# A change to a kernel

A Trainium2 kernel in raw Bass. Each change is traced through the code before it is run; then its result is given, and at the end why.

## The inputs

The reference program's inputs, by name, type and shape:

~~~text
x: float32 [32, 128, 128]
ctx_1024: float32 [32, 128, 128]
L0_xattn_Wq: float32 [128, 128]
L0_xattn_bq: float32 [128]
L0_xattn_Wk: float32 [128, 128]
L0_xattn_bk: float32 [128]
L0_xattn_Wv: float32 [128, 128]
L0_xattn_bv: float32 [128]
L0_xattn_Wo: float32 [128, 128]
L0_xattn_bo: float32 [128]
L0_ffn_conf_w: float32 [8, 128]
L0_ffn_conf_b: float32 [8]
L0_ffn_gate_w: float32 [8, 512, 128]
L0_ffn_up_w: float32 [8, 512, 128]
L0_ffn_down_w: float32 [8, 128, 512]
L0_ffn_wealth: float32 [8]
~~~

## The kernel

This version passes the check below. Parts that the changes do not touch are left out, as marked.

~~~python
import math
from contextlib import ExitStack
import concourse.bass as bass
from concourse import mybir
ALU = mybir.AluOpType
ACT = mybir.ActivationFunctionType
AX_X = mybir.AxisListType.X
F32 = mybir.dt.float32
F16 = mybir.dt.float16
BF16 = mybir.dt.bfloat16
U32 = mybir.dt.uint32
I32 = mybir.dt.int32
# ... lines 13 to 18 left out
def attention_moe_kernel(nc, x_tok, ctx_t, qk_pack, vo_pack, bias_pack, w_pack, out_tok):
    L, NB, D = x_tok.shape
    E, _, I3 = w_pack.shape
    I = I3 // 3
    H, HD = 16, D // 16
    UB = 4
    UNITS = NB // UB
# ... lines 26 to 33 left out
    TOP = 2
# ... lines 35 to 38 left out
    ROW = D + 2
    BLOCKS = (NT * TOP + E * (P - 1)) // P
# ... lines 41 to 44 left out
    FULL = (FULL_UNITS * UT * TOP - E * (TT - 1)) // TT
# ... lines 46 to 56 left out
    assert L == P and D == P and E == UNITS and HD == 8 and L == 2 * CH
    with ExitStack() as ctx:
# ... lines 59 to 116 left out
        x2hat_both = sb("x2hat", [P, 2, UB, P])
        x2hat = [x2hat_both[:, i] for i in range(2)]
# ... lines 119 to 125 left out
        hot = sb("hot", [P, TOP, UB, E])
        chosen = sb("chosen", [P, UB, E], BF16)
        chosen_sum = sb("chosen_sum", [P, E])
        before = sb("before", [P, E], BF16)
# ... lines 130 to 134 left out
        place = sb("place", [P, TOP, UB, E])
        rows_to = [sb(f"rows_to{i}", [P, TOP, UB], U32) for i in range(2)]
        pair_id = sb("pair_id", [P, UB, TOP], U32)
        unit_ids = sb("unit_ids", [P, UB, TOP], U32)
        unit_start = sb("unit_start", [P, UB, TOP], U32)
        token_rows = [sb(f"token_rows{i}", [P, UB, TOP, ROW]) for i in range(2)]
        row_halves = [rows[:].rearrange("p b s r -> p (b s r)").bitcast(F16).rearrange("p (b s r) -> p b s r", b=UB, s=TOP) for rows in token_rows]
        row_ids = [rows[:].rearrange("p b s r -> p (b s r)").bitcast(U32).rearrange("p (b s r) -> p b s r", b=UB, s=TOP) for rows in token_rows]
# ... lines 143 to 217 left out
        BACK = UB * TOP * P
        def back_of(flat):
            return flat.rearrange("p (b s d) -> p b s d", b=UB, s=TOP)
# ... lines 221 to 227 left out
        by_token = nc.dram_tensor("by_token", (NT * TOP, D), F32, kind="Internal").ap()
# ... lines 229 to 282 left out
        row_hi_done = sem("row_hi_done")
        row_lo_done = sem("row_lo_done")
        row_id_done = sem("row_id_done")
        id_next = sem("id_next")
# ... lines 287 to 344 left out
        def units(body, last_body):
            for u in range(UNITS - 1):
                body(u, u % 2)
            last_body(UNITS - 1, (UNITS - 1) % 2)
        DVE_OUTS = [2, 3, 4, 5, 6]
        HALVES = [slice(UNITS * UB - UB, UNITS * UB - UB // 2), slice(UNITS * UB - UB // 2, UNITS * UB)]
        def tiles(engine, step, ahead=0):
# ... lines 352 to 379 left out
        def tail_bank(u):
            return bank[4] if last(u) else bank[7]
        def first(u):
            return isinstance(u, int) and u == 0
        def last(u):
            return isinstance(u, int) and u == UNITS - 1
        @block.sync
        def _(sp):
# ... lines 388 to 437 left out
            def load_tile(i, k):
                if i == 0:
                    sp.wait_ge(full_table, FULL_TABLE)
                    for rows in dispatched:
                        sp.wait_ge(rows, 16 * UB * TOP * FULL_UNITS // 2)
                if i == FULL - 3:
                    pad()
                if i == FULL:
                    sp.wait_ge(padded, 16 * (E + 1))
                    sp.wait_ge(table, ROWS_AT)
                    for rows in dispatched:
                        sp.wait_ge(rows, 16 * NB * TOP // 2)
# ... lines 450 to 454 left out
                sp.dma_start_transpose(xgT[:, k, :, 0:size(i) * P], by_expert_halves[bass.ds(at, size(i) * P), 0:2 * D]).then_inc(xgT_loaded[k], 16)
                sp.dma_start(row_meta[:, i % METAS, 0:size(i)], by_expert[bass.ds(at, size(i) * P), D:D + 2].rearrange("(s p) r -> p s r", s=size(i))).then_inc(meta_loaded[i % METAS], 16)
# ... lines 457 to 463 left out
            def load_last(j):
                i = LAST + j
                at = row_of(i)
                sp.dma_start_transpose(last_xgT[j][:, :, 0:size(i) * P], by_expert_halves[bass.ds(at, size(i) * P), 0:2 * D]).then_inc(last_loaded[j], 16)
                sp.dma_start(last_meta[:, j, 0:size(i)], by_expert[bass.ds(at, size(i) * P), D:D + 2].rearrange("(s p) r -> p s r", s=size(i))).then_inc(last_loaded[j], 16)
# ... lines 469 to 474 left out
            back = by_token.rearrange("(u b t s) d -> u t b s d", u=UNITS, b=UB, s=TOP)
# ... lines 476 to 498 left out
        def _(pool):
            n_made = [0]
            def made(ins):
                ins.then_inc(const_made, 1)
                n_made[0] += 1
                pool.wait_ge(const_made, n_made[0])
            def rstd(mv_done, mv, ve, nm, ve_done, rs, rs_done, shift, shift_done, u):
                pool.wait_ge(mv_done, UB * (u + 1))
                pool.tensor_tensor(nm[:], zero[:], mv[:, :, 0], ALU.subtract).then_inc(ve_done, 1)
                pool.tensor_tensor(ve[:], mv[:, :, 1], eps[:], ALU.add).then_inc(ve_done, 1)
                pool.wait_ge(ve_done, 2 * u + 2)
                pool.tensor_tensor(rs[:], ve[:], minus_half[:], ALU.pow).then_inc(rs_done, 1)
                pool.wait_ge(rs_done, u + 1)
                pool.tensor_tensor(shift[:], nm[:], rs[:], ALU.mult).then_inc(shift_done, 1)
            def front(u):
                if u >= 1:
                    pool.wait_ge(xhat_done, UB * u)
                rstd(mv1_done, mv1, ve1, nm1, ve1_done, rstd1, rstd1_done, shift1, shift1_done, u)
            def tail(u):
                rstd(mv2_done, mv2, ve2, nm2, ve2_done, rstd2, rstd2_done, shift2, shift2_done, u)
            def tail_rows(u, par):
# ... lines 520 to 530 stand in the diff
                        scatter(u, b, s)
            def scatter(u, b, s):
# ... lines 533 to 555 stand in the diff
                    scatter(u - 2, 0, 1)
                    pool.wait_ge(x2T_copied, u)
                    scatter(u - 2, 1, 0)
                    pool.wait_ge(qk_done, 2 * (u + 2))
                    scatter(u - 2, 1, 1)
                    pool.wait_ge(lg_tanh, u)
# ... lines 562 to 573 stand in the diff
            made(pool.memset(eps[:], EPS))
            made(pool.memset(seed_bias[:], SEED_BIAS))
            made(pool.memset(half_one[:], 0.5))
            made(pool.memset(half_scale[:], 0.5 / WSCALE))
            made(pool.memset(zero[:], 0.0))
            made(pool.memset(forbid[:], 0.0))
            for half in range(2):
                rows = slice(half * CH, half * CH + CH)
                made(pool.affine_select(forbid[rows, :], forbid[rows, :], [[1, CH]], ALU.is_ge, LOWEST, base=0, channel_multiplier=-1))
            ones_h = ones[:, 0:H].rearrange("p (r j) -> p r j", r=RG)
            made(pool.affine_select(headsel[:], ones_h, [[-4 * HD, RG], [-HD, 4]], ALU.is_ge, 0.0, base=0, channel_multiplier=1))
            made(pool.affine_select(headsel[:], headsel[:], [[4 * HD, RG], [HD, 4]], ALU.is_ge, 0.0, base=HD - 1, channel_multiplier=-1))
            front(0)
            made(pool.iota(iota8[:], [[1, E]], base=0, channel_multiplier=0, allow_small_or_imprecise_dtypes=True))
            made(pool.memset(ones_b[:], 1.0))
            made(pool.memset(zero_b[:], 0.0))
            made(pool.tensor_copy(ident_b[:], ident[:]))
            made(pool.affine_select(earlier[:], ones_b[:], [[1, P]], ALU.is_gt, 0.0, base=0, channel_multiplier=-1))
            made(pool.iota(region[:], [[REGION, E]], base=0, channel_multiplier=0, allow_small_or_imprecise_dtypes=True))
            made(pool.iota(pair_id[:], [[TOP * L, UB], [1, TOP]], base=0, channel_multiplier=TOP))
            made(pool.iota(full_no[:], [[TB, FULL]], base=0, channel_multiplier=0, allow_small_or_imprecise_dtypes=True))
# ... lines 595 to 605 left out
            made(pool.memset(unit_ids[:], TOP * UT))
            made(pool.memset(unit_start[:], 0))
            made(pool.memset(pad_row[:], 0.0))
            made(pool.memset(pad_row[:, D + 1:D + 2], FAR))
            made(pool.tensor_copy(pad_row[:, D + 1:D + 2].bitcast(U32), pad_row[:, D + 1:D + 2]))
# ... lines 611 to 613 left out
                        least = stored_by(cut, k)
                        pool.memset(least_counts[:, g, k:k + 1], float(least)).then_inc(early_made, 1)
                        pool.memset(more_counts[:, g, k:k + 1], float(stored_by(TILES, k) - least)).then_inc(early_made, 1)
            def biases():
                n = [0]
                def part(ins):
                    ins.then_inc(bias_made, 1)
                    n[0] += 1
                    pool.wait_ge(bias_made, n[0])
                pool.wait_ge(bias_loaded, 16)
                lifted = bias_given[:, 0:QK].rearrange("p (m d) -> p m d", m=2)
                part(pool.tensor_tensor(lifted, lifted, ones[:].unsqueeze(1).to_broadcast([P, 2, P]), ALU.add))
                part(pool.memset(bias_rows[:], 0.0))
                part(pool.tensor_copy(bias_part[0], bias_given))
                part(pool.tensor_copy(bias_rows[0:1, :], bias_part[0][0:1, :]))
                part(pool.tensor_tensor(bias_rest, bias_given, bias_part[0], ALU.subtract))
                part(pool.tensor_copy(bias_part[1], bias_rest))
                part(pool.tensor_copy(bias_rows[32:33, :], bias_part[1][32:33, :]))
                part(pool.tensor_tensor(bias_rest, bias_rest, bias_part[1], ALU.subtract))
                part(pool.tensor_copy(bias_part[0], bias_rest))
# ... lines 634 to 644 stand in the diff
            def tile_step(i, k):
                pool.wait_ge(y_done, blocks(i + 1))
                for s in range(size(i)):
                    number = row_number[:, i % METAS, s, 1:2] if i < LAST else last_number[:, i - LAST, s, 1:2]
                    pool.indirect_dma_start(by_token, bass.IndirectOffsetOnAxis(ap=number, axis=0),
                                            y_sb[:, k, s, :], None, bounds_check=NT * TOP - 1,
                                            oob_is_err=False).then_inc(y_stored[k], 16)
                if i == 2:
                    tail_rows(UNITS - 1, (UNITS - 1) % 2)
                if 5 <= i < 5 + UB:
                    dispatch(UNITS - 1, [i - 5])
            tiles(pool, tile_step)
        @block.scalar
        def _(act):
            def weights(u, par, m):
                act.wait_ge(w_loaded[par][m], 16 * (u // 2) + 16)
                act.activation(w_both[:, u, 0, m * I:(m + 1) * I], w_raw[par][:, m, :], ACT.Copy, scale=WSCALE).then_inc(whi_done, 1)
            def norm(dst, u, rs, shift, done):
                for b in range(UB):
                    act.activation(dst[:, b, :], x_all[:, bass.ds(u * UB + b, 1), :].rearrange("p o d -> p (o d)"),
                                   ACT.Identity, bias=shift[:, b:b + 1], scale=rs[:, b:b + 1]).then_inc(done, 1)
            def front_norm(u):
                act.wait_ge(shift1_done, u + 1)
                if not first(u):
                    act.wait_ge(xT_ps, u)
                norm(xhat, u, rstd1, shift1, xhat_done)
            def tail_norm(u, par):
                act.wait_ge(shift2_done, u + 1)
                if u >= 2:
                    act.wait_ge(row_lo_done, TOP * (u - 1))
                norm(x2hat[par], u, rstd2, shift2, x2hat_done)
            def front_copy_x(u):
                act.wait_ge(xT_ps, u + 1)
                act.activation(xT[:], bank[0][:], ACT.Copy).then_inc(xT_copied, 1)
# ... lines 679 to 692 left out
            def front_keys(u, par, js):
# ... lines 694 to 696 left out
                for j in js:
                    act.activation(Kexp[par][:, :, j, :], kT[:].rearrange("p (c s) -> p c s", s=CH), ACT.Copy,
                                   scale=headmask[:, j:j + 1]).then_inc(kexp_done, 1)
            def z_seed(u):
                act.wait_ge(z_done, UB * (u + 1))
                if first(u):
# ... lines 703 to 711 left out
            def off_scores(u, b):
                act.wait_ge(scores_ps, UB * u + b + 1)
                if b >= 2 or not first(u):
                    act.wait_ge(av_done, UB * u + b - 1)
                act.activation(Pm_banks[b % 2][:, 2:RG, :], scores4[:, 2:RG, 0:2 * SPAN], ACT.Relu).then_inc(off_done, 1)
            def tail_x2(u, par):
                act.wait_ge(x2T_ps, u + 1)
                act.activation(x2T[:], tail_bank(u), ACT.Copy).then_inc(x2T_copied, 1)
            def tail_rows(u, par):
                act.wait_ge(x2hat_done, UB * (u + 1))
                if u >= 2:
                    act.wait_ge(dispatched[par], 16 * UB * TOP * (u // 2))
                act.activation(row_halves[par][:, :, :, 0:D], x2hat[par][:].unsqueeze(2).to_broadcast([P, UB, TOP, D]), ACT.Copy).then_inc(row_hi_done, 1)
# ... lines 725 to 727 left out
            def tail_tanh2(u):
                act.wait_ge(vdiff_done, u + 1)
                if not first(u):
                    act.wait_ge(weights_done, TOP * u)
                act.activation(vtanh[:], vdiff[:], ACT.Tanh, scale=0.5).then_inc(vtanh_done, 1)
            def tail_weights(u, par):
                act.wait_ge(vtanh_done, u + 1)
                for s, sign in enumerate((-1.0, 1.0)):
                    act.activation(token_rows[par][:, :, s, D], vtanh[:], ACT.Identity, bias=half_scale[:],
                                   scale=sign * 0.5 / WSCALE).then_inc(weights_done, 1)
            def body(u, par):
                if first(u):
                    off_scores(u, 0)
                for m in range(3):
                    weights(u, par, m)
                if not first(u):
                    off_scores(u, 0)
                if u + 1 < PLAIN:
                    front_neg(u + 1, 0)
                front_exp(u + 1, 0)
                front_norm(u + 1)
                off_scores(u, 1)
                front_keys(u + 1, 1 - par, range(2))
                front_copy_x(u + 1)
                if not first(u):
                    tail_norm(u - 1, 1 - par)
                off_scores(u, 2)
                if u + 1 < PLAIN:
                    front_neg(u + 1, 1)
                if not first(u):
                    tail_x2(u - 1, 1 - par)
                front_exp(u + 1, 1)
                z_seed(u)
                if not first(u):
                    tail_tanh1(u - 1)
                front_keys(u + 1, 1 - par, range(2, 4))
                off_scores(u, 3)
                z_series(u)
                if not first(u):
# ... lines 767 to 774 stand in the diff
                z_seed(u)
# ... lines 776 to 785 stand in the diff
            act.activation(exp_warm[:], ones[:, 0:1], ACT.Exp)
            front_norm(0)
            act.wait_ge(const_dve, 5)
            front_neg(0, 0)
            front_copy_x(0)
            front_exp(0, 0)
            front_neg(0, 1)
            front_exp(0, 1)
            front_keys(0, 0, range(1))
            units(body, last_body)
            def results(i, kk):
                act.wait_ge(y_ps, i + 1)
                if i < LAST:
                    act.wait_ge(meta_loaded[i % METAS], 16 * (i // METAS) + 16)
                else:
                    act.wait_ge(last_loaded[i - LAST], 32)
                if at_least(i, 4):
                    act.wait_ge(y_stored[kk], stored_before(i))
                for s in range(size(i)):
                    act.activation(y_sb[:, kk, s, :], bank[6 + kk % 2][:, s * P:(s + 1) * P], ACT.Copy,
# ... lines 806 to 813 left out
            def high(i, k, q):
# ... lines 815 to 818 left out
                act.activation(hid_hi[:, k % 2, slot, :], hid[:, slot, :], ACT.Copy).then_inc(hi_done, 1)
            def tile_step(i, k):
# ... lines 821 to 835 left out
                if i == 3:
                    tail_rows(UNITS - 1, (UNITS - 1) % 2)
# ... lines 838 to 844 left out
            def copy_out(u):
                act.wait_ge(sum_ps, u + 1)
                act.activation(x_all[:, u * UB:(u + 1) * UB, :].rearrange("p b d -> p (b d)"), bank[u], ACT.Copy).then_inc(act_out_done, 1)
# ... lines 848 to 861 left out
        def _(dve):
# ... lines 863 to 906 left out
            def front_z(u, par):
                if not first(u):
                    dve.wait_ge(o_done, u)
                for b in range(UB):
                    cols = slice(b * L, (b + 1) * L)
                    dve.tensor_tensor_scan(Z[:, cols], ones[:], qT[par][:, cols], 0.0, ALU.mult, ALU.subtract).then_inc(z_done, 1)
# ... lines 913 to 921 left out
            def mask_scores(u, b):
                dve.wait_ge(scores_ps, UB * u + b + 1)
                if b >= 2 or not first(u):
                    dve.wait_ge(av_done, UB * u + b - 1)
                dve.tensor_scalar(Pm_banks[b % 2][:, 0:2, :], scores4[:, 0:2, 0:2 * SPAN], 0.0, None, ALU.max).then_inc(diag_done, 1)
            def tail_o(u, par):
                dve.wait_ge(av_done, UB * (u + 1))
                dve.wait_ge(rz_done, u + 1)
                dve.tensor_tensor(oT[:], bank[6][:], Z[:], ALU.mult).then_inc(o_done, 1)
# ... lines 931 to 934 left out
            def tail_bids(u):
                dve.wait_ge(lg_tanh, u + 1)
                if first(u):
# ... lines 938 to 945 left out
                dve.tensor_tensor(vdiff[:], top[:, :, 1], top[:, :, 0], ALU.subtract).then_inc(vdiff_done, 1)
            def tail_choose(u):
# ... lines 948 to 952 left out
                        dve.wait_ge(router, step[0])
                for b in range(UB):
                    done(dve.max_index(topi[:, b, :], top[:, b, :], bids[:, b, :]), wait=(b == UB - 1))
                for s in range(TOP):
                    done(dve.tensor_tensor(hot[:, s], iota8[:].unsqueeze(1).to_broadcast([P, UB, E]),
                                           topi[:, :, s:s + 1].to_broadcast([P, UB, E]), ALU.is_equal), wait=(s == 1))
                done(dve.tensor_tensor(chosen[:], hot[:, 0], hot[:, 1], ALU.add))
            def tail_place(u):
                dve.wait_ge(rank_ps, u + 1)
                for g, (_, under) in enumerate(GROUPS):
                    if u == under:
                        dve.tensor_tensor(early_to[:, g, :], tail_bank(u)[0:1, 96:96 + E], region[0:1, :], ALU.add).then_inc(early_counts, 1)
                dve.tensor_tensor(rank[:], tail_bank(u)[:, 64:64 + UB * E].rearrange("p (b e) -> p b e", b=UB),
                                  region[:].unsqueeze(1).to_broadcast([P, UB, E]), ALU.add).then_inc(placing, 1)
                dve.tensor_reduce(chosen_sum[:], chosen[:].rearrange("p b e -> p e b"), AX_X, ALU.add).then_inc(placing, 1)
                dve.wait_ge(placing, 3 * u + 2)
                dve.tensor_tensor(place[:], hot[:], rank[:].unsqueeze(1).to_broadcast([P, TOP, UB, E]), ALU.mult).then_inc(placing, 1)
                dve.tensor_tensor(before[:], before[:], chosen_sum[:], ALU.add).then_inc(before_done, 1)
                dve.wait_ge(placing, 3 * u + 3)
                if u >= 2:
# ... lines 973 to 978 stand in the diff
                dve.scalar_tensor_tensor(w_both[:, u, 1, cols], w_raw[par][:, m, :], WSCALE, w_both[:, u, 0, cols], ALU.mult, ALU.subtract).then_inc(wlo_done, 1)
            n_full = [0]
            def full_entry(ins):
                ins.then_inc(full_table, 1)
                n_full[0] += 1
                dve.wait_ge(full_table, n_full[0])
            row_bits = P.bit_length() - 1
            def full_segments():
                dve.wait_ge(full_ps, 1)
                full_entry(dve.tensor_copy(full_u[:], bank[0][0:1, 0:E]))
                full_entry(dve.tensor_scalar(full_u[:], full_u[:], row_bits + 1, 1, ALU.logical_shift_right, ALU.logical_shift_left))
                full_entry(dve.tensor_copy(full[:], full_u[:]))
                full_entry(dve.tensor_tensor_scan(full_to[:], ones[0:1, 0:E], full[:], 0.0, ALU.mult, ALU.add))
                full_entry(dve.scalar_tensor_tensor(full_step[:], full[:], float(-P), region[0:1, 1:2].to_broadcast([1, E]), ALU.mult, ALU.add))
            def full_tiles():
                each_full = [1, FULL, E]
                full_entry(dve.tensor_tensor(full_passed[:], full_no[:].unsqueeze(2).to_broadcast(each_full), full_to[:].unsqueeze(1).to_broadcast(each_full), ALU.is_ge))
                full_entry(dve.tensor_tensor(full_rows, full_passed[:], full_step[:].unsqueeze(1).to_broadcast(each_full), ALU.mult))
                full_entry(dve.tensor_reduce(full_row[:], full_rows, AX_X, ALU.add))
                full_entry(dve.scalar_tensor_tensor(row_at[:, 0:FULL], full_no[:], float(P), full_row[:], ALU.mult, ALU.add))
# ... lines 999 to 1008 left out
            def table_taken():
                entry(dve.tensor_scalar(taken_to[:, 1:1 + E], full_to[:], float(TB * FULL), None, ALU.min))
                entry(dve.tensor_tensor(taken[:], taken_to[:, 1:1 + E], taken_to[:, 0:E], ALU.subtract))
                entry(dve.scalar_tensor_tensor(seg_base[:, 0:E], taken[:], float(P), seg_base[:, 0:E], ALU.mult, ALU.add))
            def table_segments():
# ... lines 1014 to 1019 left out
                entry(dve.tensor_tensor(seg[:, 0:E], seg[:, 0:E], taken[:], ALU.subtract))
            def table_steps():
                entry(dve.tensor_tensor_scan(seg_to[:], ones[0:1, 0:SEGS], seg[:], 0.0, ALU.mult, ALU.add))
                entry(dve.scalar_tensor_tensor(seg_base[:, E:SEGS], seg[:, 0:E], float(P), seg_base[:, 0:E], ALU.mult, ALU.add))
                entry(dve.tensor_tensor(seg_step[:], seg_base[:, 1:SEGS + 1], seg_base[:, 0:SEGS], ALU.subtract))
# ... lines 1025 to 1063 left out
            def body(u, par):
                if first(u):
                    mask_scores(u, 0)
                    front_v(0, 0)
                else:
                    tail_o(u - 1, 1 - par)
                front_v(u + 1, 1 - par)
                if not first(u):
                    mask_scores(u, 0)
                    tail_x1(u - 1)
                    tail_stats(u - 1)
                    tail_aggregate(u - 1)
                elu_k(u + 1, 1 - par)
                mask_scores(u, 1)
                front_z(u, par)
                for m in range(3):
                    weights(u, par, m)
                mask_scores(u, 2)
                if u + 2 < UNITS:
                    dve.wait_ge(shift1_done, u + 2)
                    front_stats(u + 2, par)
                    front_aggregate(u + 2)
                elu_q(u + 1, 1 - par)
                front_zerr(u)
                if not first(u):
                    tail_bids(u - 1)
                    tail_choose(u - 1)
                mask_scores(u, 3)
                front_rz(u)
                if not first(u):
                    tail_place(u - 1)
            def last_body(u, par):
                tail_o(u - 1, 1 - par)
                mask_scores(u, 0)
                tail_x1(u - 1)
                tail_stats(u - 1)
                tail_aggregate(u - 1)
                mask_scores(u, 1)
                front_z(u, par)
                full_segments()
                mask_scores(u, 2)
                front_zerr(u)
                mask_scores(u, 3)
# ... lines 1107 to 1116 stand in the diff
                    dve.tensor_scalar(Kexp[0][:, :, j, :], kT[:].rearrange("p (c s) -> p c s", s=CH), headmask[:, j:j + 1], None,
                                      ALU.mult).then_inc(kexp_done, 1)
            dve.memset(Vexp[0][:], 0.0)
            front_stats(0, 0)
            front_aggregate(0)
            dve.wait_ge(qk_loaded, 16)
            for b_c, b_n, b_1 in ((bk_c, bk_neg, bk_one), (bq_c, bq_neg, bq_one)):
                dve.tensor_scalar(b_n[:], b_c, -1.0, None, ALU.mult).then_inc(const_dve, 1)
                dve.tensor_scalar(b_1[:], b_c, 1.0, None, ALU.add).then_inc(const_dve, 1)
            dve.wait_ge(const_made, N_EARLY)
            dve.tensor_reduce(headmask[:], headsel[:].rearrange("p r j -> p j r"), AX_X, ALU.add).then_inc(const_dve, 1)
            dve.memset(Vexp[1][:], 0.0)
            dve.wait_ge(const_dve, 5)
            elu_k(0, 0)
            first_keys(range(1, 4))
            elu_q(0, 0)
            dve.wait_ge(shift1_done, 1)
            front_stats(1, 1)
            front_aggregate(1)
            dve.wait_ge(const_loaded, 16)
# ... lines 1137 to 1143 stand in the diff
                dve.wait_ge(up_ps, step + 1)
                if at_least(i, 1):
                    dve.wait_ge(lo_done, step - 1)
                dve.scalar_tensor_tensor(hid[:, slot, :], bank[2 + slot], 1.0 / WSCALE, silu[:, slot, :],
                                         ALU.mult, ALU.mult).then_inc(hid_done, 1)
            def low(i, k, q):
                slot = half_slot(i, q)
                dve.wait_ge(hi_done, blocks(i) + q + 1)
                dve.tensor_tensor(hid_lo[:, k % 2, slot, :], hid[:, slot, :], hid_hi[:, k % 2, slot, :], ALU.subtract).then_inc(lo_done, 1)
            def tile_step(i, k):
                hidden(i, k, 0)
# ... lines 1155 to 1160 stand in the diff
                    if i == 4 and q == 0:
                        tail_bids(UNITS - 1)
                if i == 0:
                    tail_stats(UNITS - 1)
                    tail_aggregate(UNITS - 1)
                if i == 1:
                    table_taken()
                if i == 4:
                    tail_choose(UNITS - 1)
                if i == 6:
                    tail_place(UNITS - 1)
                if i == 8:
                    table_segments()
                if i == 9:
                    table_steps()
                if i == 10:
                    table_rows()
                if i == 11:
                    table_columns()
                if i == 18:
# ... lines 1181 to 1209 left out
        def _(pe):
            def front_transpose_x(u):
                pe.wait_ge(xhat_done, UB * (u + 1))
                if not first(u):
# ... lines 1214 to 1243 left out
            def scores(u, par, b):
                if b >= 1 or not first(u):
# ... lines 1246 to 1258 left out
                            rows = slice(32 * r, 32 * r + 32)
                            ins = pe.matmul(scores4[:, r, j * SPAN + at:j * SPAN + at + n], Kexp[par][rows, c, 2 * j:2 * j + 2, :],
                                            qT[par][rows, c * CH:c * CH + n], start=False, stop=True, skip_group_check=True)
                ins.then_inc(scores_ps, 1)
            def values(u, par, b):
                if b == 0:
                    pe.wait_ge(vexp_done, 2 * (u + 1))
                    if not first(u):
                        pe.wait_ge(o_done, u)
                pe.wait_ge(diag_done, UB * u + b + 1)
                pe.wait_ge(off_done, UB * u + b + 1)
                for h in range(2):
                    c = 2 * b + h
                    at, n = (0, L) if h == 0 else (L, CH)
                    for j in range(2):
                        for r in range(RG):
                            ins = pe.matmul(bank[6][32 * r:32 * r + 32, c * CH:c * CH + n], Vexp[par][:, c, 2 * r:2 * r + 2, :].rearrange("p g k -> p (g k)")[:, 16 * j:16 * j + 32],
                                            Pm[:, b % 2, 2 * r + j, at:at + n],
                                            start=(b == 0 and h == 0 and j == 0), stop=(h == 1 and j == 1), skip_group_check=True)
                ins.then_inc(av_done, 1)
            def full_count():
# ... lines 1280 to 1286 stand in the diff
                pe.matmul(tail_bank(u).rearrange("p (b d) -> p b d", b=UB), ones_b[:], bias_rows[:, QK:QK + P].unsqueeze(1).to_broadcast([P, UB, P]),
                          start=True, stop=False, skip_group_check=True)
                pe.wait_ge(o_done, u + 1)
                for b in range(UB):
                    ins = pe.matmul(tail_bank(u)[:, b * P:(b + 1) * P], oT[:, b * L:(b + 1) * L], Wo_s, start=False, stop=True, skip_group_check=True)
                ins.then_inc(ao_ps, 1)
            def tail_x2(u, par):
                pe.wait_ge(x2hat_done, UB * (u + 1))
                for b in range(UB):
                    ins = pe.transpose(tail_bank(u)[:, b * L:(b + 1) * L], x2hat[par][:, b, :], ident[:])
                ins.then_inc(x2T_ps, 1)
            def tail_logits(u):
                pe.wait_ge(x2T_copied, u + 1)
                pe.matmul(tail_bank(u)[:, 0:UB * E].rearrange("p (b e) -> p b e", b=UB), ones_b[:], bias_rows[:, QK + P:BIAS].unsqueeze(1).to_broadcast([P, UB, E]),
                          start=True, stop=False, skip_group_check=True)
                for b in range(UB):
                    ins = pe.matmul(tail_bank(u)[:, b * E:(b + 1) * E], x2T[:, b * L:(b + 1) * L], confT, start=False, stop=True, skip_group_check=True)
                ins.then_inc(lg_ps, 1)
            def tail_rank(u):
                pe.wait_ge(router, ROUTER * u + ROUTER)
                if not first(u):
                    pe.wait_ge(before_done, u)
                ps = tail_bank(u)[:, 64:64 + UB * E]
                if any(u == under for _, under in GROUPS):
                    pe.matmul(tail_bank(u)[:, 96:96 + E], ones_b[:], before[:], start=True, stop=True, skip_group_check=True)
                pe.matmul(ps, earlier[:], chosen[:].rearrange("p b e -> p (b e)"), start=True, stop=False, skip_group_check=True)
                for b in range(UB - 1):
                    pe.matmul(ps[:, (b + 1) * E:].rearrange("p (n e) -> p n e", e=E), ones_b[:],
                              chosen[:, b:b + 1, :].to_broadcast([P, UB - 1 - b, E]), start=False, stop=False, skip_group_check=True)
                pe.matmul(ps.rearrange("p (b e) -> p b e", b=UB), ones_b[:], before[:].unsqueeze(1).to_broadcast([P, UB, E]),
                          start=False, stop=True, skip_group_check=True).then_inc(rank_ps, 1)
            def zeros(n, begin, into=6):
                for _ in range(n):
                    pe.matmul(bank[into].rearrange("p (b t) -> p b t", b=UB), zero_b[:], ones_b[:].unsqueeze(1).to_broadcast([P, UB, P]),
                              start=begin, stop=True, skip_group_check=True)
            def body(u, par):
                if not first(u):
                    tail_out(u - 1)
                front_project_k(u + 1, 1 - par)
                if first(u):
                    front_values(1, 1)
                scores(u, par, 1)
                values(u, par, 0)
                front_transpose_x(u + 1)
                scores(u, par, 2)
                front_project_q(u + 1)
                if not first(u):
                    tail_x2(u - 1, 1 - par)
                values(u, par, 1)
                if not first(u):
                    tail_logits(u - 1)
                scores(u, par, 3)
                if u < UNITS - 2:
                    front_values(u + 2, par)
                values(u, par, 2)
                if not first(u):
                    tail_rank(u - 1)
                values(u, par, 3)
                scores(u + 1, 1 - par, 0)
            def last_body(u, par):
                full_count()
                tail_out(u - 1)
                zeros(4, True)
                scores(u, par, 1)
                values(u, par, 0)
                zeros(3, False)
                scores(u, par, 2)
                values(u, par, 1)
                scores(u, par, 3)
                zeros(6, False)
                tail_x2(u - 1, 1 - par)
                values(u, par, 2)
# ... lines 1359 to 1366 stand in the diff
            pe.wait_ge(qk_loaded, 16)
            front_project_k(0, 0)
            pe.wait_ge(const_loaded, 16)
            front_values(0, 0)
            front_transpose_x(0)
            front_project_q(0)
            pe.wait_ge(const_made, N_ZERO)
            zeros(11, True, into=5)
            pe.wait_ge(const_made, N_IDENT)
            scores(0, 0, 0)
            pe.wait_ge(const_dve, 5)
            pe.wait_ge(const_made, N_MADE)
            units(body, last_body)
            def all_count():
                pe.wait_ge(before_done, UNITS)
                pe.matmul(tail_bank(UNITS - 1)[:, 96:96 + E], ones_b[:], before[:], start=True, stop=True).then_inc(count_ps, 1)
            def weights_of(i, col, at):
                if size(i) == TB:
                    return w_flat[:, bass.ds(col + at, P)], w_flat[:, bass.ds(col + W1 + at, P)]
                held = single_w[single_of(i)]
# ... lines 1387 to 1427 left out
                            pe.matmul(ps, hid_hi[:, k % 2, slot, h], low, start=False, stop=False, skip_group_check=True)
                    pe.wait_ge(lo_done, blocks(i) + q + 1)
                    for c in chunks:
                        high, _ = weights_of(i, col, 2 * I + c * P)
                        for s in range(size(i)):
                            ps = bank[6 + k % 2][:, s * P:(s + 1) * P]
                            h = slice((c % per) * n + s * P, (c % per) * n + (s + 1) * P)
                            ins = pe.matmul(ps, hid_lo[:, k % 2, slot, h], high, start=False, stop=(c == IC - 1), skip_group_check=True)
                ins.then_inc(y_ps, 1)
            def load_cols(i, n):
                _, cols = nc.values_load_multi_w_load_instructions(
                    cols_at[0:1, bass.ds(i, n + 1)], engines=(mybir.EngineType.PE,), min_val=0, max_val=(E - 1) * COLS,
                    skip_runtime_bounds_check_because="the table holds min(column, (E - 1) * COLS)")
                return cols
            def tile_steps(i, n, cols, following):
                for j in range(n):
                    k = (i + j) % 4
                    gate_up(i + j, k, cols[1 + j])
                    if j == n - 1 and following:
                        if i + n == FULL:
# ... lines 1448 to 1453 stand in the diff
                    if at_least(i + j, 1):
                        down(i + j - 1, (k - 1) % 4, cols[j])
                    if i + j == 2:
                        tail_x2(UNITS - 1, (UNITS - 1) % 2)
                    if i + j == 3:
                        tail_logits(UNITS - 1)
                    if i + j == 7:
                        all_count()
                return more if following else None
            TURN = 8
            assert FULL % TURN == 0 and TILES % TURN == 0
            pe.wait_ge(wlo_done, 3 * E)
            pe.wait_ge(full_table, FULL_TABLE)
            held_cols = load_cols(0, TURN)
            for i in range(0, TILES, TURN):
                held_cols = tile_steps(i, TURN, held_cols, TURN if i + TURN < TILES else 0)
            down(TILES - 1, (TILES - 1) % 4, None)
            pe.wait_ge(silu_done, blocks(TILES))
            for u in (0, 1):
                pe.wait_ge(y_loaded[u], 16)
# ... lines 1474 to 1512 left out
~~~

## The check

Each version is built for the chip and then run in the instruction-level simulator with its race detector on. The run must end, and the outputs must be finite and agree with the reference within bounds. A version can fail by a data race, a semaphore race, a deadlock, NaN or inf, wrong values, a read of memory that it has not written, or a refusal by the build. The simulator fills memory that was never written with NaN and refuses most reads of bytes that still belong to an earlier tile. The race detector takes semaphore waits and drains, with what follows from them, as order. Queue order serves between TensorE's matmuls and transposes, except in the row-tile case below; on another engine it does not order a compute instruction's write after an earlier compute instruction's read, whatever the distance. It also counts as data races, when nothing orders them, two engines on one PSUM bank and 32-partition quadrant, reads included; two matmuls from different row tiles of one tiling mode into one bank and quadrant; and two Pool instructions in which different Q7 cores both read or both write the same 16 partitions, the cores being counted from each operand's start partition. A wait on an engine's compute instruction covers its earlier compute instructions. Most reads of SBUF or PSUM bytes last written under another tensor's name are refused, padding included.

## Change 1, to the kernel above

~~~diff
--- before.py
+++ after.py
@@ -520,11 +520,17 @@
                 pool.wait_ge(row_hi_done, u + 1)
                 for s in range(TOP):
                     pool.tensor_tensor(row_halves[par][:, :, s, D:2 * D], x2hat[par][:], row_halves[par][:, :, s, 0:D], ALU.subtract).then_inc(row_lo_done, 1)
+                tail_ids(u, par)
+            def first_low(u, par):
+                pool.wait_ge(row_hi_done, u + 1)
+                pool.tensor_tensor(row_halves[par][:, :, 0, D:2 * D], x2hat[par][:], row_halves[par][:, :, 0, 0:D], ALU.subtract).then_inc(row_lo_done, 1)
+            def tail_ids(u, par):
                 if not first(u):
                     pool.wait_ge(id_next, u)
                 pool.tensor_tensor(row_ids[par][:, :, :, D + 1], pair_id[:], unit_start[:], ALU.add).then_inc(row_id_done, 1)
             def dispatch(u, batches):
                 if 0 in batches:
+                    pool.wait_ge(row_lo_done, TOP * (u + 1))
                     rows_ready(u)
                 for b in batches:
                     for s in range(TOP):
@@ -533,23 +539,19 @@
                 pool.indirect_dma_start(by_expert, bass.IndirectOffsetOnAxis(ap=rows_to[u % 2][:, s, b:b + 1], axis=0),
                                         token_rows[u % 2][:, b, s, :], None).then_inc(dispatched[u % 2], 16)
             def rows_ready(u):
-                pool.wait_ge(row_lo_done, TOP * (u + 1))
                 pool.wait_ge(weights_done, TOP * (u + 1))
                 pool.wait_ge(rows_to_done, u + 1)
                 pool.wait_ge(row_id_done, u + 1)
                 pool.tensor_tensor(unit_start[:], unit_start[:], unit_ids[:], ALU.add).then_inc(id_next, 1)
             def body(u, par):
-                if not last(u):
-                    front(u + 1)
                 if u >= 2:
                     tail_rows(u - 2, par)
-                if last(u):
-                    dispatch(u - 2, [0])
                 if not first(u):
                     tail(u - 1)
                 if u == UNITS - 2:
                     dispatch(u - 2, range(UB))
-                elif u >= 2 and not last(u):
+                elif u >= 2:
+                    pool.wait_ge(row_lo_done, TOP * (u - 1))
                     rows_ready(u - 2)
                     scatter(u - 2, 0, 0)
                     pool.wait_ge(off_done, UB * u + 3)
@@ -562,12 +564,25 @@
                     scatter(u - 2, 2, 0)
                     pool.wait_ge(top_done, UB * u)
                     scatter(u - 2, 2, 1)
+                    front(u + 2)
                     pool.wait_ge(off_done, UB * u + 4)
                     scatter(u - 2, 3, 0)
                     pool.wait_ge(av_done, UB * u + 4)
                     scatter(u - 2, 3, 1)
-                elif u >= 2:
-                    dispatch(u - 2, [1, 2, 3])
+                else:
+                    front(u + 2)
+            def last_body(u, par):
+                first_low(u - 2, par)
+                tail_ids(u - 2, par)
+                rows_ready(u - 2)
+                scatter(u - 2, 0, 0)
+                scatter(u - 2, 1, 0)
+                tail(u - 1)
+                for b in range(2, UB):
+                    scatter(u - 2, b, 0)
+                pool.wait_ge(row_lo_done, TOP * (u - 1))
+                for b in range(UB):
+                    scatter(u - 2, b, 1)
             made(pool.memset(ones[:], 1.0))
             made(pool.affine_select(ident[:], ones[:], [[1, P]], ALU.is_equal, 0.0, base=0, channel_multiplier=-1))
             made(pool.memset(minus_half[:], -0.5))
@@ -634,11 +649,12 @@
                 part(pool.tensor_copy(bias_rows[64:65, :], bias_part[0][64:65, :]))
                 assert n[0] == N_BIAS, n[0]
             counts()
-            body(0, 0)
+            front(1)
             biases()
-            for u in range(1, UNITS):
+            for u in range(UNITS - 1):
                 body(u, u % 2)
-            tail_rows(UNITS - 2, (UNITS - 2) % 2)
+            last_body(UNITS - 1, (UNITS - 1) % 2)
+            tail_ids(UNITS - 2, (UNITS - 2) % 2)
             dispatch(UNITS - 2, range(UB - 1))
             tail(UNITS - 1)
             dispatch(UNITS - 2, range(UB - 1, UB))
@@ -767,8 +783,12 @@
                     tail_tanh2(u - 1)
                     tail_rows(u - 1, 1 - par)
                     tail_weights(u - 1, 1 - par)
+            def second_low(u, par):
+                act.wait_ge(row_lo_done, TOP * u + 1)
+                act.activation(row_halves[par][:, :, 1, D:2 * D], row_halves[par][:, :, 0, D:2 * D], ACT.Copy).then_inc(row_lo_done, 1)
             def last_body(u, par):
                 off_scores(u, 0)
+                second_low(u - 2, par)
                 for m in range(3):
                     weights(u, par, m)
                 off_scores(u, 1)
@@ -776,10 +796,10 @@
                 off_scores(u, 2)
                 tail_norm(u - 1, 1 - par)
                 off_scores(u, 3)
+                tail_rows(u - 1, 1 - par)
                 tail_x2(u - 1, 1 - par)
                 z_series(u)
                 tail_tanh1(u - 1)
-                tail_rows(u - 1, 1 - par)
                 tail_tanh2(u - 1)
                 tail_weights(u - 1, 1 - par)
             act.wait_ge(const_made, 1)
@@ -973,6 +993,9 @@
                     dve.wait_ge(dispatched[u % 2], 16 * UB * TOP * (u // 2))
                 with nc.allow_low_precision(reason="a row's number is a whole number, exact in any of the types"):
                     dve.tensor_reduce(rows_to[u % 2][:], place[:], AX_X, ALU.add).then_inc(rows_to_done, 1)
+            def tail_low(u, par, s):
+                dve.wait_ge(row_hi_done, u + 1)
+                dve.tensor_tensor(row_halves[par][:, :, s, D:2 * D], x2hat[par][:], row_halves[par][:, :, s, 0:D], ALU.subtract).then_inc(row_lo_done, 1)
             def weights(u, par, m):
                 dve.wait_ge(whi_done, 3 * u + m + 1)
                 cols = slice(m * I, (m + 1) * I)
@@ -1107,10 +1130,12 @@
                 full_tiles()
                 for m in range(3):
                     weights(u, par, m)
+                for s in range(TOP):
+                    tail_low(u - 1, 1 - par, s)
                 front_rz(u)
+                tail_o(u, par)
                 tail_bids(u - 1)
                 tail_choose(u - 1)
-                tail_place(u - 1)
             def first_keys(js):
                 dve.wait_ge(qk_done, 1)
                 for j in js:
@@ -1137,7 +1162,6 @@
             dve.tensor_scalar(wealth_half[:], wealth_b, 0.5, None, ALU.mult).then_inc(const_dve, 1)
             dve.wait_ge(const_made, N_MADE)
             units(body, last_body)
-            tail_o(UNITS - 1, (UNITS - 1) % 2)
             def hidden(i, k, q):
                 step, slot = blocks(i) + q, half_slot(i, q)
                 dve.wait_ge(silu_done, step + 1)
@@ -1155,6 +1179,7 @@
                 if size(i) == TB:
                     hidden(i, k, 1)
                 if i == 0:
+                    tail_place(UNITS - 2)
                     tail_x1(UNITS - 1)
                 for q in range(size(i)):
                     low(i, k, q)
@@ -1280,7 +1305,7 @@
                 pe.wait_ge(before_done, FULL_UNITS)
                 pe.matmul(bank[0][:, 0:E], ones_b[:], before[:], start=True, stop=True).then_inc(full_ps, 1)
             def tail_out(u):
-                if not first(u):
+                if not first(u) and not last(u):
                     pe.wait_ge(rows_to_done, u)
                 if first(u):
                     pe.wait_ge(bias_made, N_BIAS)
@@ -1359,8 +1384,6 @@
                 values(u, par, 3)
                 tail_logits(u - 1)
                 zeros(12, True, into=5)
-                tail_rank(u - 1)
-                zeros(6, True, into=5)
             pe.wait_ge(const_made, 2)
             for _ in range(8):
                 pe.matmul(bank[5][:, 0:P], ident[:], ident[:], start=True, stop=True)
@@ -1448,6 +1471,7 @@
                             pe.wait_ge(table, TABLE)
                         more = load_cols(i + n, following)
                     if i + j == 0:
+                        tail_rank(UNITS - 2)
                         tail_out(UNITS - 1)
                     if i + j == 6:
                         tail_rank(UNITS - 1)
~~~

### Trace

1. Hunks in order.
   - Pool `tail_rows` is split; `first_low` and `tail_ids` are new (`row_halves`, `row_ids`, `row_lo_done`, `row_id_done`, `id_next`).
   - The `row_lo_done` wait moves from `rows_ready` into `dispatch` and the callers.
   - Pool `body` issues `front(u + 2)` late; a Pool `last_body` is new.
   - Pool's main sequence becomes `front(1)`, the bodies, `last_body`, a bare `tail_ids(UNITS - 2)`, then the dispatches.
   - ACT gains `second_low`, and its `tail_rows` moves up.
   - DVE gains `tail_low`, `tail_o` moves into `last_body`, and `tail_place(UNITS - 2)` moves to tile 0.
   - PE `tail_out` drops one wait for the last unit; `tail_rank(UNITS - 2)` moves to tile step 0 (`bank[7]`).

   For the numbers below UNITS is taken as 8, since `E == UNITS` and the tile is `iota8`. Units alternate between slots 0 and 1.

2. `front(u + 2)`: can it starve DVE or ACT?
   - At u = 0, DVE waits `shift1_done >= 2`, supplied by `front(1)`, which precedes the loop.
   - At u = 3, `front(5)` waits `xhat_done >= 20`, which ACT's `front_norm(4)` meets in its body 3. It also needs the `mv1_done` of `front_aggregate(5)`, which DVE issues after `mask_scores(3,2)`. Pool's preceding wait on `top_done` concerns `tail_bids(2)`, later still on DVE, so nothing circular appears.
   - The last is `front(7)` in body 5; body 6 takes the `dispatch` branch and issues none.
   - `rstd1` and `shift1` are rewritten only after the `xhat_done` wait covers ACT's reads. `mv1` is rewritten by DVE only after `shift1_done`. This closes.

3. `row_lo_done` now has three writers: can a wait be met by the wrong one?
   - Pool makes 1 to 10 for units 0 to 4, and `first_low(5)` makes 11.
   - ACT `second_low(5)` waits `TOP * u + 1` = 11 and makes 12.
   - DVE `tail_low(6)` waits `row_hi_done >= 7`, which comes from ACT's `tail_rows(6)`, after `second_low` on ACT. A wait on ACT's instruction covers its earlier ones, so DVE's 13 and 14 follow 12.
   - Pool waits 12 in `last_body` and 14 in `dispatch(6, ...)`, before its own 15 and 16 for unit 7.

   Each threshold has one possible supplier.

4. Unit 5's low halves, slot 1.
   - `first_low` waits `row_hi_done >= 6`. ACT's matching instruction had itself waited `dispatched[1] >= 16 * 8 * 2 = 256`, the completion of unit 3's scatters. So `first_low` and the `tail_ids(5)` after it write slot 1 safely.
   - The s = 0 scatters are issued after `rows_ready(5)`. It has no `row_lo_done` wait; is Pool's low half visible to them? `tail_ids` comes after `first_low` on Pool, and `pool.wait_ge(row_id_done, u + 1)` waits on it, covering `first_low`.
   - The s = 1 scatters follow the wait for 12.
   - ACT writes only s = 1 bytes while the s = 0 DMAs read other bytes.

   No fault in slot 1.

5. Unit 6's low halves on DVE. `tail_low(6)` writes slot 0 columns `D:2 * D`. The earlier readers are unit 4's scatters. `dve.wait_ge(row_hi_done, 7)` follows ACT's wait `dispatched[0] >= 16 * 8 * 3 = 384`, so the write is ordered. The operands are SBUF, with at most two tensor inputs, as in the Pool form. For progress, ACT's `tail_rows(6)` needs `off_scores(7,3)`, `x2hat_done` and the DMAs; DVE has already issued its `mask_scores(7,3)`, so no cycle shows.

6. Unit 6's row numbers: does the bare `tail_ids(6, 0)` keep its order against unit 4's scatters?
   - The write is `pool.tensor_tensor(row_ids[par][:, :, :, D + 1], ...)` with par 0. `row_ids[0]` is a bitcast view of `token_rows[0]`.
   - The reads are `scatter(4, b, s)`, issued by `dispatch(u - 2, range(UB))` in Pool's body 6. Each DMA reads `token_rows[0][:, b, s, :]`, all ROW = D + 2 columns, so column D + 1 is included.
   - In the earlier code the same write stood in `tail_rows(UNITS - 2, ...)` behind `pool.wait_ge(row_hi_done, u + 1)` = 7, which carried ACT's 384 wait. That line stays in `tail_rows` and does not go into `tail_ids`, whose only wait is `id_next >= 6`, Pool's own increment from `rows_ready(5)`.

7. Could another wait reach `dispatched[0] >= 384` for Pool between body 6 and this write? Pool's waits there on other engines' work, one by one:
   - `row_hi_done >= 6`: ACT's `tail_rows(5)`, which waited slot 1 only.
   - `weights_done >= 12`: ACT's `tail_weights(5)`, in body 6, before `tail_rows(6)`.
   - `rows_to_done >= 6`: DVE's `tail_place(5)`, which waited `dispatched[1]`. DVE's `tail_place(4)` waited `dispatched[0] >= 256`, unit 2's count.
   - `mv2_done >= 28` in `tail(6)`: DVE's `tail_aggregate(6)`, ahead of `tail_low` on DVE. It depends on PE's `tail_out(6)`, which waits `rows_to_done >= 6`.
   - `row_lo_done >= 12`: `second_low`, which stands before `tail_rows(6)` on ACT.

   The 384 waits printed on ACT and DVE are ACT's `tail_rows(6)` and DVE's `tail_place(6)`, now in tile 0; neither is behind these. SP's `load_tile` also waits on `dispatched`, but none of Pool's waits listed leads back to SP's tile loads. Queue position gives nothing: the Trainium skill (DMA: Bandwidth & Descriptors) says a completion semaphore is the ordering a kernel author has for DMAs, and issuing a DMA from Pool's queue does not complete it. The DMA read of column D + 1 and Pool's write are therefore unordered.

8. Remaining places, briefly.
   - `tail_rank(6)` writes `bank[7]` at step 0, and DVE reads it in `tail_place(6)`. The later `down(1)` into `bank[7]` depends on hidden values DVE makes after that read.
   - `tail_out(7)` uses `bank[4]`, so the dropped `rows_to_done` wait does not guard `bank[7]` there.
   - `dispatch(6)` gets `rows_to_done >= 7` from DVE tile 0, which does not wait on Pool's later tile work in the printed lines.
   - `tail_norm(7)` overwrites `x2hat[1]` after 12, covering Pool's read in `first_low(5)` and ACT's in `tail_rows(5)`.
   - `tail_choose(7)` at tile 4 rewrites `hot` and `chosen` after tile 0's `tail_place(6)`.

   No deadlock shows.

9. Weighing. The semaphore counts and the other moved work hold. The bare `tail_ids(UNITS - 2)` has lost the transitive wait on unit 4's scatter DMAs, and the detector counts semaphore order rather than elapsed time, so the report does not depend on timing. The values would probably still be right, since the DMAs are old by then. Forecast: a data race on `token_rows0`, column D + 1, between Pool's write and the scatter's read. The remaining doubt is a wait in left-out lines.

Verdict before the run: it fails with a data race (chance of passing: 10 in 100).

### Result

The version failed with a data race.

~~~text
RaceCondition: Single-core race (core 0)
WRITE(token_rows0) without proper synchronization with prior op READ(token_rows0) that updates dispatched0 to 272, but this WRITE only waited on dispatched0 >= 256. The prior op is SDMA packets on SWDGE queue 0 (qPoolDynamic) engines 0,1,2,3,4,5,6,7,8,9,10,11,12,13,14,15 (#32 on engine 0).
Prior Instruction I-1567 :  PL DMACopy out=[dt.float32@by_expert_set:[[130, 35072], [1, 130]]] in=[dt.float32@token_rows0_set:[[1040, 128], [1, 130]], dt.uint32@rows_to0_set:[[8, 128], [1, 1]], R[Pool_last_index_1565]] queue=qPoolDynamic mode=Copy oob_is_err=True cce_op=AluOpType.bypass single_packet=False ant_dge_precooked=False  update:S[dispatched0]+=16
Current Instruction I-1630 :  PL TensorTensor wait:S[id_next]>=6 out=[dt.uint32@token_rows0_set+129:[[1040, 128], [130, 8]]] in=[dt.uint32@pair_id_set:[[8, 128], [1, 8]], dt.uint32@unit_start_set:[[8, 128], [1, 8]]] op=AluOpType.add  update:S[row_id_done]++1
~~~

## Trying a fix

Steps 6 and 7 found it: the bare `tail_ids(UNITS - 2, ...)` is I-1630, waiting only for `id_next` 6, and I-1567 is unit 4's first scatter, taking `dispatched0` from 256 to 272. Pool needs the 384 behind `row_hi_done` 7 before that write.

~~~diff
--- before.py
+++ after.py
@@ -655,4 +655,5 @@
                 body(u, u % 2)
             last_body(UNITS - 1, (UNITS - 1) % 2)
+            pool.wait_ge(row_hi_done, UNITS - 1)
             tail_ids(UNITS - 2, (UNITS - 2) % 2)
             dispatch(UNITS - 2, range(UB - 1))
~~~

ACT's `tail_rows(6)` raises `row_hi_done` to 7 after its wait for 384, so every unit 4 scatter precedes Pool's write. Pool has already issued `tail(6)`, which ACT needs, and `dispatch(6)` would wait for the dependent `row_lo_done` 14 anyway, so no new deadlock shows. The same call's other use follows `first_low`. What remains is a second fault behind the first, likely in left-out lines. Chance of passing: 86 in 100.

The patched version passed the check.

The pass confirms that waiting for 7 on `row_hi_done` orders the write and leaves no other reported fault; the patched version was not run on a chip. The patch cures the fault and keeps the whole change. It gives up only the overlap of the row-number write with ACT's `tail_rows(6)`; the next call, `dispatch`, waits for that step anyway. The call of `tail_ids` in `last_body` is not its only other use, as the try has it: `tail_rows` also calls it, and there `pool.wait_ge(row_hi_done, u + 1)` stands before the call, so that call needs no patch.

## Why change 1 failed

The deciding rule is in the Trainium skill's DMA page: only the full count on a completion semaphore tells that a DMA is done. Issuing the scatter from Pool's queue is therefore no order for a later Pool write.

Before the change, the write stood in `tail_rows`, behind `pool.wait_ge(row_hi_done, u + 1)`, which carried ACT's wait for the scatters. The split left that wait behind.

A chip has the same hazard: a late scatter could carry unit 6's row id. Whether the bytes do go wrong there was not run.

The trace in hindsight. Steps 6 and 7 decided it, and both hold: the first found that `tail_ids` kept only the `id_next` wait, the second that none of Pool's other waits leads to 384 on `dispatched[0]`. The value 6 in the message's `id_next` wait also confirms the eight units assumed in step 1.

The doubt in step 9 about a wait in left-out lines is settled by the message, which gives the count that the write had waited for. The guess there that the values "would probably still be right" stays not run. The moved work in steps 2 to 5 and 8 also stands in the patched version, so the simulator accepts it.

To carry over. When a helper is split so that part of it can be called alone, list the waits left in the other part and what each carried indirectly. Here a `row_hi_done` wait was also the order of a Pool write after the slot's earlier scatter DMAs.
